# A change to a kernel

A Trainium2 kernel in raw Bass. Each change is traced through the code before it is run; then its result is given, and at the end why.

## The inputs

From the reference program:

~~~python
kernel_name = 'mk_gps_d1_gnn_r8_305a37'
~~~

The reference program's inputs, by name, type and shape:

~~~text
x: float32 [12500, 256]
src: int32 [200000]
dst: int32 [200000]
L0_gnn_weight: float32 [256, 256]
L0_gnn_attn_l: float32 [4, 64]
L0_gnn_attn_r: float32 [4, 64]
L0_mix_Wq: float32 [256, 256]
L0_mix_Wk: float32 [256, 256]
L0_mix_Wv: float32 [256, 256]
L0_mix_Wm: float32 [256, 256]
L0_mix_W1: float32 [512, 512]
L0_mix_W2: float32 [512, 256]
L0_mix_g1: float32 [256]
L0_mix_b1: float32 [256]
L0_mix_g2: float32 [256]
L0_mix_b2: float32 [256]
L0_ffn_sW1: float32 [256, 256]
L0_ffn_sb1: float32 [256]
L0_ffn_sW2: float32 [256, 128]
L0_ffn_sb2: float32 [128]
L0_ffn_sW3: float32 [128, 256]
L0_ffn_sb3: float32 [256]
L0_ffn_eW1: float32 [4, 256, 128]
L0_ffn_eb1: float32 [4, 128]
L0_ffn_eW2: float32 [4, 128, 64]
L0_ffn_eb2: float32 [4, 64]
L0_ffn_eW3: float32 [4, 64, 256]
L0_ffn_eb3: float32 [4, 256]
L0_ffn_gW: float32 [256, 4]
L0_ffn_gb: float32 [4]
~~~

## The kernel

This version passes the check below. Parts that the changes do not touch are left out, as marked.

~~~python
from contextlib import ExitStack
import concourse.bass as bass
from concourse import mybir
F32 = mybir.dt.float32
F32R = mybir.dt.float32r
I32 = mybir.dt.int32
ALU = mybir.AluOpType
ACT = mybir.ActivationFunctionType
AXX = mybir.AxisListType.X
N_NODES = 12500
C = 256
HEADS, HEAD_CH = 4, 64
MIX_HEADS, MIX_CH = 8, 32
EXPERTS, TOPK = 4, 2
LN_EPS, ATT_EPS = 1e-5, 1e-6
P = 128
R = 125
T = 4
GR = R * T
NG = N_NODES // GR
CK = C // P
BANK = 512
XT_W = C + HEADS
XA_W = XT_W + HEADS
KX_W = C + 2
W_AT, W_TOTAL = {}, 0
# ... lines 27 to 30 left out
def gps_layer(nc, A):
    ctx = ExitStack()
    with ctx:
        def sb(name, shape, dt=F32, stack=ctx):
            return stack.enter_context(nc.sbuf_tensor(name, shape, dt))
        sems = {}
        def sem(name):
            if name not in sems:
                sems[name] = ctx.enter_context(nc.semaphore("s_" + name))
            return sems[name]
        def need(eng, name, count):
            if not (isinstance(count, int) and count <= 0):
                eng.wait_ge(sem(name), count)
        table_xt = nc.dram_tensor("table_xt", [N_NODES, XT_W], F32)
        table_al = nc.dram_tensor("table_al", [N_NODES, HEADS], F32)
# ... lines 46 to 63 left out
        b2_bc = sb("b2_bc", [R, C])
# ... lines 65 to 68 left out
        e2_bias = sb("e2_bias", [P, 2])
        gate_bias = sb("gate_bias", [P, 1])
        beats = sb("beats", [R, EXPERTS, 2, EXPERTS])
        neg_half = sb("neg_half", [R, T])
        eps = sb("eps", [R, T])
        gate_rows = sb("gate_rows", [R, T, P])
        rs1 = sb("rs1", [R, T])
        xb = [sb(f"xb{n}", [R, T, C]) for n in range(2)]
        bn = sb("bn", [R, T, 6])
        mv = [sb(f"mv_{n}", [R, T, 2]) for n in "xmyz"]
        rs = [sb(f"rs_{n}", [R, T]) for n in "xmyz"]
        nm = [sb(f"nm_{n}", [R, T]) for n in "xmyz"]
        veps = [sb(f"veps_{n}", [R, T]) for n in "xmyz"]
        nmean = [sb(f"nmean_{n}", [R, T]) for n in "xmyz"]
        LX, LM, LY, LZ = range(4)
        ctx1 = ExitStack()
        w_raw = sb("w_raw", [P, W_TOTAL], stack=ctx1)
        wk_raw = sb("wk_raw", [P, CK, C], stack=ctx1)
        wk_hi = sb("wk_hi", [P, CK, C], F32R, stack=ctx1)
        wk_lo = sb("wk_lo", [P, CK, C], F32R, stack=ctx1)
        wx_raw = sb("wx_raw", [P, CK, XA_W], stack=ctx1)
# ... lines 90 to 102 left out
        xn1 = [sb(f"xn1_{n}", [R, T, C], stack=ctx1) for n in range(2)]
# ... lines 104 to 115 left out
        row_n = sb("row_n", [R, T, C])
        row_z = sb("row_z", [R, T, C])
        base = sb("base", [R, T, C])
        xmid = [sb(f"xmid{n}", [R, T, C]) for n in range(2)]
# ... lines 120 to 134 left out
        e1_lo = sb("e1_lo", [P, 4, GR], F32R)
        s2_hi = sb("s2_hi", [P, GR], F32R)
        s2_lo = sb("s2_lo", [P, GR], F32R)
        relu = [sb(f"relu{n}", [P, 2, GR]) for n in range(3)]
        logits = sb("logits", [P, GR])
        idx = [sb(f"idx{n}", [R, 2, T], I32) for n in range(2)]
        xg = sb("xg", [R, T, XT_W])
        ag = sb("ag", [R, T, HEADS])
        soft = sb("soft", [R, 2, T, 4])
        soft_s = sb("soft_s", [R, 2, T])
        cmpb = sb("cmpb", [R, T, EXPERTS, 2, EXPERTS])
        rank = sb("rank", [R, T, EXPERTS])
        top_e = sb("top_e", [R, T, EXPERTS])
        top_s = sb("top_s", [R, T])
        top_hi = sb("top_hi", [R, T, EXPERTS], F32R)
        gateT = sb("gateT", [P, GR], F32R)
        gnn = sb("gnn", [R, T, HEAD_CH])
        psum = ctx.enter_context(nc.psum_tensor("psum", [P, 8, BANK], F32))
        def colT(b, n=None):
            return psum[:, b, 0:GR] if n is None else psum[:, b:b + n, 0:GR]
        def rowt(b, j, w=C):
            return psum[0:R, b + j // 2, (j % 2) * C:(j % 2) * C + w]
        def rows4(b):
            return psum[0:R, b:b + 2, :].rearrange("p b (j n) -> p (b j) n", j=2)
        def wslice(t, name, chunk, lo=0, n=None):
            at, cols = W_AT[name]
            at += chunk * cols + lo
            return t[:, at:at + (cols if n is None else n)]
        def split_mm(pe, out, w, x, first, last):
            (wh, wl), (xh, xl) = w, x
            pe.matmul(out, wh, xh, start=first, stop=False)
            pe.matmul(out, wh, xl, start=False, stop=False)
            return pe.matmul(out, wl, xh, start=False, stop=last)
        block = ctx.enter_context(nc.Block())
        def steps(eng, step, first, last):
            turns = (last - first) // 2
            with eng.Fori(first, first + 2 * turns, 2) as i:
                step(i, first % 2)
                step(i + 1, (first + 1) % 2)
            for i in range(first + 2 * turns, last):
                step(i, i % 2)
        def dma16(v, par):
            return 16 * (v // 2 + 1) if isinstance(v, int) else 8 * (v - par) + 16
        def load_idx(sp, v, par):
            sp.dma_start(idx[par][:, 0, :], src_rows[v]).then_inc(sem(f"idx{par}"), 16)
            sp.dma_start(idx[par][:, 1, :], dst_rows[v]).then_inc(sem(f"idx{par}"), 16)
        def wr(name, chunks):
            at, cols = W_AT[name]
            return w_raw[:, at:at + chunks * cols].rearrange("p (c n) -> p c n", c=chunks)
        def rows_of(name):
            return A[name].rearrange("(c p) n -> p c n", p=P)
        def column(name):
            return A[name].rearrange("(c p) -> p c", p=P)
# ... lines 188 to 217 left out
        def enter_phase2(eng):
            for name in ("p1_pe", "p1_act", "p1_dve", "p1_pool", "tables"):
                need(eng, name, 1)
        @block.sync
        def _(sp):
            def load_x(v, par, prefix):
                sp.dma_start(xb[par][:], x_rows[v]).then_inc(sem(f"{prefix}{par}"), 16)
            load_x(0, 0, "x")
            for to, of in first_loads:
                sp.dma_start(to, of).then_inc(sem("w_first"), 16)
            load_x(1, 1, "x")
            need(sp, "zeroed", 1)
            for to, of in later_loads:
                sp.dma_start(to, of, allow_slow_non_contiguous=True).then_inc(sem("w_later"), 16)
            def phase1(v, par, more=True):
                if more:
                    need(sp, "xn1", v + 1)
                    load_x(v + 2, par, "x")
                need(sp, "xts", 2 * (v + 1))
                sp.dma_start(xt_rows[v], xts[par][:, :, 0:XT_W]).then_inc(sem(f"tab{par}"), 16)
                sp.dma_start(al_rows[v], xts[par][:, :, XT_W:XA_W]).then_inc(sem(f"tab{par}"), 16)
            steps(sp, phase1, 0, NG - 3)
            for v in range(NG - 3, NG):
                phase1(v, v % 2, more=v + 2 < NG)
            need(sp, "xn1", NG)
            load_x(0, 0, "y")
            load_x(1, 1, "y")
            need(sp, "tab0", 32 * ((NG + 1) // 2))
            need(sp, "tab1", 32 * (NG // 2))
            sp.nop().then_inc(sem("tables"), 1)
            enter_phase2(sp)
            load_idx(sp, 0, 0)
            load_idx(sp, 1, 1)
            def phase2(i, par, a=True, c=True, more=True):
                if a and more:
                    need(sp, "gath", 128 * (i + 1))
                    load_idx(sp, i + 2, par)
                if c:
                    need(sp, "out", i - 1)
                    sp.dma_start(out_rows[i - 2], xmid[par][:]).then_inc(sem(f"st{par}"), 16)
                if a and more:
                    need(sp, "t", i + 1)
                    load_x(i + 2, par, "y")
            phase2(0, 0, c=False)
            phase2(1, 1, c=False)
            steps(sp, phase2, 2, NG - 2)
            for i in range(NG - 2, NG + 2):
                phase2(i, i % 2, a=i < NG, more=False)
            need(sp, "st0", 16 * ((NG + 1) // 2))
            need(sp, "st1", 16 * (NG // 2))
        @block.tensor
        def _(pe):
            def transposes(src, b, done):
                for c in range(CK):
                    for j in range(T):
                        last = pe.transpose(psum[:, b + c, j * R:(j + 1) * R], src[:, j, c * P:(c + 1) * P],
                                            ident[0:R, 0:R])
                last.then_inc(sem(done), 1)
            def tile(t, c, j):
                return t[:, c, j * R:(j + 1) * R]
            def p1_transpose(v, par):
                need(pe, "xn1", v + 1)
                need(pe, "x1T", v)
                transposes(xn1[par], 0, "x1t")
            def p1_k(v, par):
                need(pe, "x1T", v + 1)
                need(pe, "kf", v)
                for j in range(T):
                    for c in range(CK):
                        last = split_mm(pe, rowt(2, j), (tile(x1T_hi[par], c, j), tile(x1T_lo[par], c, j)),
                                        (wk_hi[:, c, :], wk_lo[:, c, :]), c == 0, c == CK - 1)
                last.then_inc(sem("k_mm"), 1)
            def p1_table(v, par, pair):
                need(pe, "xts", 2 * v + pair)
                for j in (2 * pair, 2 * pair + 1):
                    for c in range(CK):
                        last = split_mm(pe, psum[0:R, 4 + j % 2, 0:XA_W],
                                        (tile(x1T_hi[par], c, j), tile(x1T_lo[par], c, j)),
                                        (wx_hi[:, c, :], wx_lo[:, c, :]), c == 0, c == CK - 1)
                last.then_inc(sem("xt_mm"), 1)
            def p1_kx(v, par, pair, first=False, last=False):
                if pair == 0:
                    need(pe, "k_split", v + 1)
                    need(pe, "x_split", v + 1)
                for j in (2 * pair, 2 * pair + 1):
                    for q in range(CK):
                        end = split_mm(pe, psum[:, 6 + q, 0:KX_W],
                                       (k_hi[par][:, j, q * P:(q + 1) * P], k_lo[par][:, j, q * P:(q + 1) * P]),
                                       (xr_hi[par][:, j, :], xr_lo[par][:, j, :]),
                                       first and j == 0, last and j == T - 1)
                if pair == 1:
                    end.then_inc(sem("kx"), 1)
            def phase1(v, par, kx=True, more=True):
                p1_k(v, par)
                if more:
                    p1_transpose(v + 1, 1 - par)
                for pair in range(2):
                    p1_table(v, par, pair)
                    if kx:
                        p1_kx(v - 1, 1 - par, pair, first=isinstance(v, int) and v == 1)
# ... lines 318 to 347 left out
            def w1_part(half, o, b, x):
                for c in range(CK):
                    k = 2 * half + c
                    last = split_mm(pe, colT(b), (wslice(w_hi, "W1", k, o * P, P), wslice(w_lo, "W1", k, o * P, P)),
                                    (x[0][:, c, :], x[1][:, c, :]), k == 0, k == 3)
                return last
            def hidden(name, chunk, o, b, x, n=CK):
                for c in range(n):
                    last = split_mm(pe, colT(b), (wslice(w_hi, name, chunk + c, o * P, P),
                                                  wslice(w_lo, name, chunk + c, o * P, P)),
                                    (x[0][:, c, :], x[1][:, c, :]), c == 0, c == n - 1)
                return last
            def w2_pair(i, pair, c):
                if pair == 0:
                    need(pe, "h_lo", 2 * i)
                if c:
                    need(pe, *(("s1_relu", 2 * (i - 1)), ("e1_relu", 4 * (i - 2) + 1))[pair])
                for j in (2 * pair, 2 * pair + 1):
                    for k in range(4):
                        last = split_mm(pe, rowt(0, j), (tile(h_hi, k, j), tile(h_lo, k, j)),
                                        (wslice(w_hi, "W2", k), wslice(w_lo, "W2", k)), k == 0, k == 3)
                last.then_inc(sem("w2"), 1)
            def phase2(i, par, a=True, b=True, c=True):
                xT, mT, zT = (xT_hi, xT_lo), (mT_hi, mT_lo), (z_hi, z_lo)
                if b:
# ... lines 373 to 501 left out
        def _(act):
            def normalize(out, src, which, done):
                for j in range(T):
                    last = act.activation(out[:, j, :], src(j), ACT.Identity,
                                          bias=nm[which][:, j:j + 1], scale=rs[which][:, j:j + 1])
                last.then_inc(sem(done), 1)
            def p1_norm(v, par):
                need(act, "rs_x1", v + 1)
                need(act, "x1t", v - 1)
                need(act, "x_split", v - 1)
                normalize(xn1[par], lambda j: xb[par][:, j, :], LX, "xn1")
            def p1_copyT(v, par):
                need(act, "x1t", v + 1)
                need(act, "xt_mm", 2 * (v - 1))
                act.activation(x1T_hi[par][:], colT(0, 2), ACT.Copy).then_inc(sem("x1T_hi"), 1)
            def phase1(v, par, more=2):
                need(act, "k_mm", v + 1)
                need(act, "k_split", v)
                act.activation(kf[:], rows4(2), ACT.Exp).then_inc(sem("k_exp"), 1)
                if more >= 1:
                    p1_copyT(v + 1, 1 - par)
                for pair in range(2):
                    need(act, "xt_mm", 2 * v + pair + 1)
                    if pair == 0:
                        need(act, f"tab{par}", 2 * dma16(v - 2, par))
                    act.activation(xts[par][:, 2 * pair:2 * pair + 2, :], psum[0:R, 4:6, 0:XA_W],
                                   ACT.Copy).then_inc(sem("xts"), 1)
                if more >= 2:
                    p1_norm(v + 2, par)
# ... lines 531 to 554 left out
            act.nop().then_inc(sem("p1_act"), 1)
            def relu_split(out, hi, b, bias, count, mm, done):
                need(act, mm, count)
                act.activation(out, colT(b), ACT.Relu, bias=bias)
                act.activation(hi, colT(b), ACT.Relu, bias=bias).then_inc(sem(done), 1)
            def soft_part(a, c):
                return soft[:, 0 if c else 1:2 if a else 1, :, :]
            def phase2(i, par, a=True, b=True, c=True):
# ... lines 563 to 565 left out
                if c:
                    need(act, "rs_z", i - 1)
                    need(act, "zt", i - 2)
                    normalize(row_z, lambda j: xmid[par][:, j, :], LZ, "z_norm")
                if a:
                    need(act, "rs_x", i + 1)
                    if b:
                        need(act, "mt", i)
                    normalize(row_n, lambda j: xb[par][:, j, :], LX, "x_norm")
                if b:
                    need(act, "e2_lo", i - 2)
                for o in range(2):
                    if b:
                        relu_split(relu[0][:, o, :], h_hi[:, o, :], 4 + o, h_bias[:, o:o + 1],
                                   4 * (i - 1) + o + 1, "h_mm", "h_relu")
                    if c and o == 0:
                        need(act, "zt", i - 1)
                        act.activation(z_hi[:], colT(0, 2), ACT.Copy).then_inc(sem("z_hi"), 1)
# ... lines 584 to 605 left out
                if c:
                    for e in range(EXPERTS):
# ... lines 608 to 613 left out
                        if e == 1:
                            need(act, "gates", i - 1)
                            act.activation(top_e[:], soft[:, 0, :, :], ACT.Exp).then_inc(sem("top_exp"), 1)
                if a:
                    need(act, "dt", i + 1)
# ... lines 619 to 639 left out
            enter_phase2(act)
            phase2(0, 0, b=False, c=False)
            phase2(1, 1, c=False)
            phase2(2, 0)
            steps(act, phase2, 3, NG)
            phase2(NG, NG % 2, a=False)
            phase2(NG + 1, (NG + 1) % 2, a=False, b=False)
        @block.vector
        def _(dve):
            tt, ts, stt = dve.tensor_tensor, dve.tensor_scalar, dve.scalar_tensor_tensor
            def stats(tiles, src):
                for j in tiles:
                    dve.bn_stats(bn[:, j, :], src(j))
            def aggregate(which, done):
                dve.drain()
                for j in range(T):
                    last = dve.bn_aggr(mv[which][:, j, :], bn[:, j, :])
                last.then_inc(sem(done), 1)
            def p1_stats(v, par):
                dve.drain()
                need(dve, f"x{par}", dma16(v, par))
                need(dve, "rs_x1", v)
                stats(range(T), lambda j: xb[par][:, j, :])
                aggregate(LX, "mv_x1")
            p1_stats(0, 0)
            need(dve, "w_first", 16 * len(first_loads))
            dve.tensor_copy(wk_hi[:], wk_raw[:])
            for s in range(2):
                tt(attn_prod[:, s, :, :], wx_raw[:, :, 0:C],
                   attn_bc[:, s, :].unsqueeze(1).broadcast_to([P, CK, C]), ALU.mult)
            dve.drain()
            tt(wk_lo[:], wk_raw[:], wk_hi[:], ALU.subtract)
            for s in range(2):
                dve.reduce_sum(wx_raw[:, :, C + HEADS * s:C + HEADS * (s + 1)],
                               attn_prod[:, s, :, :].rearrange("p c (h d) -> p c h d", h=HEADS), AXX)
            dve.drain()
            dve.tensor_copy(wx_hi[:], wx_raw[:])
            dve.drain()
            tt(wx_lo[:], wx_raw[:], wx_hi[:], ALU.subtract).then_inc(sem("w_split1"), 1)
            p1_stats(1, 1)
            def p1_lowT(v, par):
                need(dve, "x1T_hi", v + 1)
                tt(x1T_lo[par][:], colT(0, 2), x1T_hi[par][:], ALU.subtract).then_inc(sem("x1T"), 1)
            def phase1(v, par, more=2):
                if more >= 2:
                    p1_stats(v + 2, par)
                need(dve, "kx", v - 1)
                need(dve, "xn1", v + 1)
                if isinstance(v, int) and v < 2:
                    need(dve, "xr_ones", 1)
                dve.tensor_copy(xr_hi[par][:, :, 0:C], xn1[par][:]).then_inc(sem("xr_hi"), 1)
                need(dve, "k_exp", v + 1)
                ts(kf[:], kf[:], 1.0, None, ALU.min)
                if more >= 1:
                    p1_lowT(v + 1, 1 - par)
                dve.drain()
                stt(kf[:], rows4(2), 1.0, kf[:], ALU.add, ALU.max).then_inc(sem("kf"), 1)
                dve.drain()
                dve.tensor_copy(k_hi[par][:], kf[:]).then_inc(sem("k_hi"), 1)
# ... lines 699 to 703 left out
            def small_constants():
# ... lines 705 to 725 left out
                dve.drain()
                ts(w2_nmean[:], w2_nmean[:], -1.0 / C, None, ALU.mult).then_inc(sem("w2_mean"), 1)
                tt(gate_w[:, :, EXPERTS:2 * EXPERTS], gw_raw[:], gate_w[:, :, 0:EXPERTS], ALU.subtract)
                tt(out_bias[64:64 + EXPERTS + 1, :], ob_raw[64:64 + EXPERTS + 1, :], ob_hi[64:64 + EXPERTS + 1, :],
                   ALU.subtract)
            def second_parts(n):
                need(dve, "w_hi", n + 1)
                lo, hi = plain_parts[n]
                tt(w_lo[:, lo:hi], w_raw[:, lo:hi], w_hi[:, lo:hi], ALU.subtract)
                if n == 1:
                    for k in range(4):
                        stt(wslice(w_lo, "W2", k), wslice(w_raw, "W2", k), w2_nmean[:, k:k + 1],
                            wslice(w_hi, "W2", k), ALU.add, ALU.subtract)
                if n == 2:
                    for c in range(CK):
                        stt(wslice(w_lo, "W1", 2 + c), wslice(w_raw, "W1", 2 + c), g1_col[:, c:c + 1],
                            wslice(w_hi, "W1", 2 + c), ALU.mult, ALU.subtract)
# ... lines 743 to 757 left out
            for q in range(CK):
                last = tt(kvT[:, q, :], psum[:, 4, q * P:(q + 1) * P], head_mask[:], ALU.mult)
            last.then_inc(sem("kvT"), 1)
            second_parts(2)
            need(dve, "g_hi", 1)
            tt(g_lo[:], psum[:, 5, :].rearrange("p (q n) -> p q n", q=CK), g_hi[:],
               ALU.subtract).then_inc(sem("g_split"), 1)
            dve.nop().then_inc(sem("p1_dve"), 1)
            def soft_chain_in(i, a, c):
                lt = psum[0:R, 4, :].rearrange("p (j n) -> p j n", j=T)
                if c:
                    need(dve, "ltt", i - 1)
                    dve.tensor_copy(soft[:, 0, :, :], lt[:, :, EXPERTS:2 * EXPERTS])
                if a:
                    need(dve, "gath", 128 * (i + 1))
                    tt(soft[:, 1, :, :], ag[:], xg[:, :, C:C + HEADS], ALU.add)
                dve.drain()
                if c:
                    tt(soft[:, 0, :, :], lt[:, :, 0:EXPERTS], soft[:, 0, :, :], ALU.add).then_inc(sem("l_read"), 1)
                if a:
                    stt(soft[:, 1, :, :], soft[:, 1, :, :], 0.01, soft[:, 1, :, :], ALU.mult, ALU.max)
                s, m = soft_views(a, c)
                dve.drain()
                dve.reduce_max(m, s, AXX)
                dve.drain()
                tt(s, s, m.unsqueeze(3).broadcast_to(s.shape), ALU.subtract).then_inc(sem("soft_sub"), 1)
            def soft_views(a, c):
                lo, hi = (0 if c else 1), (2 if a else 1)
                return soft[:, lo:hi, :, :], soft_s[:, lo:hi, :]
            def soft_chain_out(i, a, c):
                s, m = soft_views(a, c)
                need(dve, "soft_exp", i + 1)
                dve.reduce_sum(m, s, AXX)
                dve.drain()
                dve.reciprocal(m, m)
                dve.drain()
                last = tt(s, s, m.unsqueeze(3).broadcast_to(s.shape), ALU.mult)
                if c:
                    last.then_inc(sem("gates"), 1)
                dve.drain()
            def compare(i):
                g = soft[:, 0, :, :]
                for n, op in enumerate((ALU.is_ge, ALU.is_gt)):
                    tt(cmpb[:, :, :, n, :], g.unsqueeze(2).broadcast_to([R, T, EXPERTS, EXPERTS]),
                       g.unsqueeze(3).broadcast_to([R, T, EXPERTS, EXPERTS]), op)
                dve.drain()
                cm = cmpb[:].rearrange("p t e n j -> p t (e n j)")
                tt(cm, cm, beats[:].rearrange("p e n j -> p (e n j)").unsqueeze(1).broadcast_to(
                    [R, T, 2 * EXPERTS * EXPERTS]), ALU.mult)
                dve.drain()
                dve.reduce_sum(rank[:], cmpb[:].rearrange("p t e n j -> p t e (n j)"), AXX)
            def top_weights(i):
                dve.drain()
                need(dve, "top_exp", i - 1)
                need(dve, "gt", i - 2)
                stt(top_e[:], rank[:], float(TOPK), top_e[:], ALU.is_lt, ALU.mult)
                dve.drain()
                dve.reduce_sum(top_s[:], top_e[:], AXX)
                dve.drain()
                dve.reciprocal(top_s[:], top_s[:])
                dve.drain()
                tt(top_e[:], top_e[:], top_s[:].unsqueeze(2).broadcast_to([R, T, EXPERTS]), ALU.mult)
                dve.drain()
                dve.tensor_copy(top_hi[:], top_e[:])
                dve.drain()
                for at in (0, 64):
                    dve.tensor_copy(gate_rows[:, :, at:at + EXPERTS], top_hi[:])
                tt(gate_rows[:, :, 32:32 + EXPERTS], top_e[:], top_hi[:], ALU.subtract).then_inc(sem("gate_rows"), 1)
            def one_over_den(i):
                need(dve, "den", i + 1)
                ts(rden[:], psum[0:R, 6, 0:T * MIX_HEADS].rearrange("p (j h) -> p j h", j=T), ATT_EPS, None, ALU.add)
                dve.drain()
                dve.reciprocal(rden[:], rden[:])
                dve.drain()
                dve.tensor_copy(rden_hi[:], rden[:])
                dve.drain()
                dve.tensor_copy(den_rows[:, :, 0:MIX_HEADS], rden_hi[:])
                tt(den_rows[:, :, 32:32 + MIX_HEADS], rden[:], rden_hi[:], ALU.subtract).then_inc(sem("den_rows"), 1)
            def graph_layer(i):
                need(dve, "base", i)
                for h in range(HEADS):
                    for j in range(T):
                        part = xg[:, j, h * HEAD_CH:(h + 1) * HEAD_CH]
                        al = soft[:, 1, j, h:h + 1]
                        if h == 0:
                            last = ts(gnn[:, j, :], part, al, nm[LX][:, j:j + 1], ALU.mult, ALU.add)
                        else:
                            last = stt(gnn[:, j, :], part, al, gnn[:, j, :], ALU.mult, ALU.add)
                    if h == HEADS - 1:
                        last.then_inc(sem("gnn"), 1)
                    dve.drain()
            def phase2(i, par, a=True, b=True, c=True):
                if b:
                    need(dve, "mT_hi", i)
                    tt(mT_lo[:], colT(0, 2), mT_hi[:], ALU.subtract).then_inc(sem("mT"), 1)
                if a:
                    dve.drain()
                    need(dve, f"y{par}", dma16(i, par))
                    need(dve, "rs_x", i)
                    stats(range(T), lambda j: xb[par][:, j, :])
                    aggregate(LX, "mv_x")
                if c:
                    need(dve, "z_hi", i - 1)
                    tt(z_lo[:], colT(0, 2), z_hi[:], ALU.subtract).then_inc(sem("zT"), 1)
                if a:
                    need(dve, "xT_hi", i + 1)
                    tt(xT_lo[:], colT(2, 2), xT_hi[:], ALU.subtract).then_inc(sem("xT"), 1)
                if a or c:
                    soft_chain_in(i, a, c)
                    soft_chain_out(i, a, c)
                if c:
                    compare(i)
                if a:
                    need(dve, "q_exp", i + 1)
                    ts(qf[:], qf[:], 1.0, None, ALU.min)
                    dve.drain()
                    stt(qf[:], colT(6, 2), 1.0, qf[:], ALU.add, ALU.max).then_inc(sem("q"), 1)
                if c:
                    top_weights(i)
                if a:
                    one_over_den(i)
                    graph_layer(i)
                if b:
                    need(dve, "w2", 2 * i - 1)
                    need(dve, "rs_y", i - 1)
                    stats((0, 1), lambda j: rowt(0, j))
                if a:
                    need(dve, "dx", i + 1)
                    tt(qf[:], qf[:], colT(6, 2), ALU.mult).then_inc(sem("q_den"), 1)
                if b:
                    need(dve, "w2", 2 * i)
                    stats((2, 3), lambda j: rowt(0, j))
                    aggregate(LY, "mv_y")
                if a:
                    need(dve, "qz_hi", i + 1)
                    tt(z_lo[:], qf[:], z_hi[:], ALU.subtract).then_inc(sem("qz"), 1)
                if b:
                    need(dve, "rs_y", i)
                    need(dve, f"st{1 - par}", dma16(i - 3, 1 - par))
                    for j in range(T):
                        last = stt(xmid[1 - par][:, j, :], rowt(0, j), rs[LY][:, j:j + 1], g2_bc[:],
                                   ALU.mult, ALU.mult)
                    last.then_inc(sem("y"), 1)
                if c:
                    need(dve, "e2_relu", 2 * (i - 1))
                    need(dve, "gb", i - 1)
                    tt(relu[0][:], relu[0][:], colT(4, 2), ALU.mult).then_inc(sem("e2g"), 1)
                if a:
                    dve.drain()
                    need(dve, "rs_m", i)
                    for pair in range(2):
                        need(dve, "m_mm", 2 * i + pair + 1)
                        stats((2 * pair, 2 * pair + 1), lambda j: rowt(6, j))
                    aggregate(LM, "mv_m")
                if c:
                    need(dve, "e2_hi", i - 1)
                    tt(h_lo[:, 0:2, :], relu[0][:], h_hi[:, 0:2, :], ALU.subtract).then_inc(sem("e2_lo"), 1)
                if b:
                    dve.drain()
                    need(dve, "base", i)
                    tt(xmid[1 - par][:], xmid[1 - par][:], base[:], ALU.add).then_inc(sem("xmid"), 1)
                    dve.drain()
                    need(dve, "rs_z", i - 1)
                    stats(range(T), lambda j: xmid[1 - par][:, j, :])
                    aggregate(LZ, "mv_z")
                if a:
                    dve.drain()
                    for j in range(T):
                        last = stt(base[:, j, :], xb[par][:, j, :], rs1[:, j:j + 1], b2_bc[:], ALU.mult, ALU.add)
                    last.then_inc(sem("t"), 1)
                if c:
                    need(dve, "out_mm", i - 1)
                    tt(xmid[par][:], xmid[par][:], rows4(2), ALU.add).then_inc(sem("out"), 1)
            enter_phase2(dve)
            need(dve, "masks", 1)
            phase2(0, 0, b=False, c=False)
            phase2(1, 1, c=False)
            phase2(2, 0)
            steps(dve, phase2, 3, NG)
            phase2(NG, NG % 2, a=False)
            phase2(NG + 1, (NG + 1) % 2, a=False, b=False)
        @block.gpsimd
        def _(pool):
            ptt, pts = pool.tensor_tensor, pool.tensor_scalar
            def rstd(which, mvs, count, done, plus_one=False):
                need(pool, mvs, count)
                ptt(veps[which][:], mv[which][:, :, 1], eps[:], ALU.add)
                pts(nmean[which][:], mv[which][:, :, 0], -1.0, None, ALU.mult)
                pool.drain()
                ptt(rs[which][:], veps[which][:], neg_half[:], ALU.pow)
                pool.drain()
                if plus_one:
                    pts(rs1[:], rs[which][:], 1.0, None, ALU.add)
                ptt(nm[which][:], nmean[which][:], rs[which][:], ALU.mult).then_inc(sem(done), 1)
            pool.memset(ident[:], 0.0)
            pool.memset(neg_half[:], -0.5)
            pool.memset(eps[:], LN_EPS)
            pool.drain()
            pool.affine_select(out=ident[:], in_=ident[:], compare_op=ALU.not_equal, fill=1.0, base=0,
                               pattern=[[-1, P]], channel_multiplier=1).then_inc(sem("ident"), 1)
            rstd(LX, "mv_x1", 1, "rs_x1")
            pool.memset(ew2_raw, 0.0)
            pool.memset(gate_bias[:], 0.0)
            pool.memset(gate_w[:].bitcast(F32), 0.0)
            pool.memset(out_bias[:].bitcast(F32), 0.0).then_inc(sem("zeroed"), 1)
            for n in range(2):
                pool.memset(xr_hi[n][:, :, C:C + 1].bitcast(F32), 1.0)
                pool.memset(xr_hi[n][:, :, C + 1:C + 2].bitcast(F32), 0.0)
                last = pool.memset(xr_lo[n][:, :, C:C + 2].bitcast(F32), 0.0)
            last.then_inc(sem("xr_ones"), 1)
            def p1_rstd(v):
                need(pool, "xn1", v)
                rstd(LX, "mv_x1", v + 1, "rs_x1")
            def phase1(v, par, more=True):
                if more:
                    p1_rstd(v + 2)
                need(pool, "xr_hi", v + 1)
                need(pool, "kx", v - 1)
                ptt(xr_lo[par][:, :, 0:C], xn1[par][:], xr_hi[par][:, :, 0:C], ALU.subtract).then_inc(sem("x_split"), 1)
                need(pool, "k_hi", v + 1)
                ptt(k_lo[par][:], kf[:], k_hi[par][:], ALU.subtract).then_inc(sem("k_split"), 1)
            p1_rstd(1)
            phase1(0, 0)
            pool.memset(beats[:], 1.0)
            pool.memset(gate_rows[:], 0.0)
            pool.memset(den_rows[:], 0.0)
            pool.drain()
            for at in (0, 64):
                pool.memset(gate_rows[:, :, at + EXPERTS:at + EXPERTS + 1], 1.0)
            for n, sign in ((0, 1), (1, -1)):
                last = pool.affine_select(out=beats[:, :, n, :], in_=beats[:, :, n, :], compare_op=ALU.is_gt, fill=0.0,
                                          base=0, pattern=[[sign, EXPERTS], [-sign, EXPERTS]], channel_multiplier=0)
            last.then_inc(sem("masks"), 1)
            phase1(1, 1)
            steps(pool, phase1, 2, NG - 3)
            for v in range(NG - 3, NG):
                phase1(v, v % 2, more=v + 2 < NG)
            pool.nop().then_inc(sem("p1_pool"), 1)
            def low(out, src, hi, done):
                ptt(out, src, hi, ALU.subtract).then_inc(sem(done), 1)
            def phase2(i, par, a=True, b=True, c=True):
                if a:
                    need(pool, f"idx{par}", 2 * dma16(i, par))
                    need(pool, "t", i)
                    need(pool, "gnn", i)
                    rstd(LX, "mv_x", i + 1, "rs_x", plus_one=True)
                    for j in range(T):
                        pool.indirect_dma_start(xg[:, j, :], None, table_xt.ap(), bass.IndirectOffsetOnAxis(
                            idx[par][:, 1, j:j + 1], 0)).then_inc(sem("gath"), 16)
                        pool.indirect_dma_start(ag[:, j, :], None, table_al.ap(), bass.IndirectOffsetOnAxis(
                            idx[par][:, 0, j:j + 1], 0)).then_inc(sem("gath"), 16)
                if b:
                    for n in range(2):
                        need(pool, "h_relu", 4 * (i - 1) + 2 * n + 2)
                        low(h_lo[:, 2 * n:2 * n + 2, :], relu[n][:], h_hi[:, 2 * n:2 * n + 2, :], "h_lo")
                if c:
                    need(pool, "s1_relu", 2 * (i - 1))
                    low(s1_lo[:], relu[2][:], s1_hi[:], "s1_lo")
                if b:
                    need(pool, "t", i)
                    need(pool, "gnn", i)
                    bv = base[:].rearrange("p j (h d) -> p j h d", h=HEADS)
                    ptt(bv, bv, gnn[:].unsqueeze(2).broadcast_to([R, T, HEADS, HEAD_CH]),
                        ALU.add).then_inc(sem("base"), 1)
                if c:
                    for n in range(2):
                        need(pool, "e1_relu", 4 * (i - 2) + 2 * n + 2)
                        low(e1_lo[:, 2 * n:2 * n + 2, :], relu[n][:], e1_hi[:, 2 * n:2 * n + 2, :], "e1_lo")
                if b:
                    need(pool, "y", i - 1)
                    rstd(LY, "mv_y", i, "rs_y")
                if c:
                    need(pool, "s2_relu", i - 1)
                    low(s2_lo[:], relu[2][:, 0, :], s2_hi[:], "s2_lo")
                if a:
                    need(pool, "m_norm", i)
                    rstd(LM, "mv_m", i + 1, "rs_m")
                if b:
                    need(pool, "z_norm", i - 1)
                    rstd(LZ, "mv_z", i, "rs_z")
            enter_phase2(pool)
            phase2(0, 0, b=False, c=False)
            phase2(1, 1, c=False)
            phase2(2, 0)
            steps(pool, phase2, 3, NG)
            phase2(NG, NG % 2, a=False)
            phase2(NG + 1, (NG + 1) % 2, a=False, b=False)
_INS = ["x", "src", "dst", "L0_gnn_weight", "L0_gnn_attn_l", "L0_gnn_attn_r", "L0_mix_Wq", "L0_mix_Wk", "L0_mix_Wv",
        "L0_mix_Wm", "L0_mix_W1", "L0_mix_W2", "L0_mix_g1", "L0_mix_b1", "L0_mix_g2", "L0_mix_b2", "L0_ffn_sW1",
        "L0_ffn_sb1", "L0_ffn_sW2", "L0_ffn_sb2", "L0_ffn_sW3", "L0_ffn_sb3", "L0_ffn_eW1", "L0_ffn_eb1",
        "L0_ffn_eW2", "L0_ffn_eb2", "L0_ffn_eW3", "L0_ffn_eb3", "L0_ffn_gW", "L0_ffn_gb"]
def kernel(**inputs):
# ... lines 1050 to 1054 left out
    for name in _INS:
        a = np.ascontiguousarray(inputs[name])
        arrays[f"in_{name}"] = a
        aps[name] = nc.dram_tensor(f"in_{name}", a.shape, mybir.dt.from_np(a.dtype), kind="ExternalInput").ap()
    aps["out"] = nc.dram_tensor("out_0", (N_NODES, C), F32, kind="ExternalOutput").ap()
# ... lines 1060 to 1063 left out
~~~

## The check

Each version is built for the chip and then run in the instruction-level simulator with its race detector on. The run must end, and the outputs must be finite and agree with the reference within bounds. A version can fail by a data race, a semaphore race, a deadlock, NaN or inf, wrong values, a read of memory that it has not written, or a refusal by the build. The simulator fills memory that was never written with NaN and refuses most reads of bytes that still belong to an earlier tile.

## Change 1, to the kernel above

~~~diff
--- before.py
+++ after.py
@@ -72,15 +72,15 @@
         neg_half = sb("neg_half", [R, T])
         eps = sb("eps", [R, T])
         gate_rows = sb("gate_rows", [R, T, P])
-        rs1 = sb("rs1", [R, T])
+        rs1 = [sb(f"rs1_{n}", [R, T]) for n in range(2)]
         xb = [sb(f"xb{n}", [R, T, C]) for n in range(2)]
-        bn = sb("bn", [R, T, 6])
-        mv = [sb(f"mv_{n}", [R, T, 2]) for n in "xmyz"]
-        rs = [sb(f"rs_{n}", [R, T]) for n in "xmyz"]
-        nm = [sb(f"nm_{n}", [R, T]) for n in "xmyz"]
-        veps = [sb(f"veps_{n}", [R, T]) for n in "xmyz"]
-        nmean = [sb(f"nmean_{n}", [R, T]) for n in "xmyz"]
-        LX, LM, LY, LZ = range(4)
+        bn = [sb(f"bn_{n}", [R, T, 6]) for n in "xmyz"]
+        mv = [sb(f"mv_{n}", [R, T, 2]) for n in "xmyzv"]
+        rs = [sb(f"rs_{n}", [R, T]) for n in "xmyzv"]
+        nm = [sb(f"nm_{n}", [R, T]) for n in "xmyzv"]
+        veps = [sb(f"veps_{n}", [R, T]) for n in "xmyzv"]
+        nmean = [sb(f"nmean_{n}", [R, T]) for n in "xmyzv"]
+        LX, LM, LY, LZ = (0, 4), 1, 2, 3
         ctx1 = ExitStack()
         w_raw = sb("w_raw", [P, W_TOTAL], stack=ctx1)
         wk_raw = sb("wk_raw", [P, CK, C], stack=ctx1)
@@ -138,8 +138,8 @@
         relu = [sb(f"relu{n}", [P, 2, GR]) for n in range(3)]
         logits = sb("logits", [P, GR])
         idx = [sb(f"idx{n}", [R, 2, T], I32) for n in range(2)]
-        xg = sb("xg", [R, T, XT_W])
-        ag = sb("ag", [R, T, HEADS])
+        xg = [sb(f"xg{n}", [R, T, XT_W]) for n in range(2)]
+        ag = [sb(f"ag{n}", [R, T, HEADS]) for n in range(2)]
         soft = sb("soft", [R, 2, T, 4])
         soft_s = sb("soft_s", [R, 2, T])
         cmpb = sb("cmpb", [R, T, EXPERTS, 2, EXPERTS])
@@ -509,7 +509,7 @@
                 need(act, "rs_x1", v + 1)
                 need(act, "x1t", v - 1)
                 need(act, "x_split", v - 1)
-                normalize(xn1[par], lambda j: xb[par][:, j, :], LX, "xn1")
+                normalize(xn1[par], lambda j: xb[par][:, j, :], LX[par], "xn1")
             def p1_copyT(v, par):
                 need(act, "x1t", v + 1)
                 need(act, "xt_mm", 2 * (v - 1))
@@ -571,7 +571,7 @@
                     need(act, "rs_x", i + 1)
                     if b:
                         need(act, "mt", i)
-                    normalize(row_n, lambda j: xb[par][:, j, :], LX, "x_norm")
+                    normalize(row_n, lambda j: xb[par][:, j, :], LX[par], "x_norm")
                 if b:
                     need(act, "e2_lo", i - 2)
                 for o in range(2):
@@ -647,20 +647,20 @@
         @block.vector
         def _(dve):
             tt, ts, stt = dve.tensor_tensor, dve.tensor_scalar, dve.scalar_tensor_tensor
-            def stats(tiles, src):
+            def stats(which, tiles, src):
                 for j in tiles:
-                    dve.bn_stats(bn[:, j, :], src(j))
+                    dve.bn_stats(bn[which % 4][:, j, :], src(j))
             def aggregate(which, done):
                 dve.drain()
                 for j in range(T):
-                    last = dve.bn_aggr(mv[which][:, j, :], bn[:, j, :])
+                    last = dve.bn_aggr(mv[which][:, j, :], bn[which % 4][:, j, :])
                 last.then_inc(sem(done), 1)
             def p1_stats(v, par):
                 dve.drain()
                 need(dve, f"x{par}", dma16(v, par))
-                need(dve, "rs_x1", v)
-                stats(range(T), lambda j: xb[par][:, j, :])
-                aggregate(LX, "mv_x1")
+                need(dve, "rs_x1", v - 1)
+                stats(LX[par], range(T), lambda j: xb[par][:, j, :])
+                aggregate(LX[par], "mv_x1")
             p1_stats(0, 0)
             need(dve, "w_first", 16 * len(first_loads))
             dve.tensor_copy(wk_hi[:], wk_raw[:])
@@ -763,14 +763,14 @@
             tt(g_lo[:], psum[:, 5, :].rearrange("p (q n) -> p q n", q=CK), g_hi[:],
                ALU.subtract).then_inc(sem("g_split"), 1)
             dve.nop().then_inc(sem("p1_dve"), 1)
-            def soft_chain_in(i, a, c):
+            def soft_chain_in(i, par, a, c):
                 lt = psum[0:R, 4, :].rearrange("p (j n) -> p j n", j=T)
                 if c:
                     need(dve, "ltt", i - 1)
                     dve.tensor_copy(soft[:, 0, :, :], lt[:, :, EXPERTS:2 * EXPERTS])
                 if a:
                     need(dve, "gath", 128 * (i + 1))
-                    tt(soft[:, 1, :, :], ag[:], xg[:, :, C:C + HEADS], ALU.add)
+                    tt(soft[:, 1, :, :], ag[par][:], xg[par][:, :, C:C + HEADS], ALU.add)
                 dve.drain()
                 if c:
                     tt(soft[:, 0, :, :], lt[:, :, 0:EXPERTS], soft[:, 0, :, :], ALU.add).then_inc(sem("l_read"), 1)
@@ -833,29 +833,31 @@
                 dve.drain()
                 dve.tensor_copy(den_rows[:, :, 0:MIX_HEADS], rden_hi[:])
                 tt(den_rows[:, :, 32:32 + MIX_HEADS], rden[:], rden_hi[:], ALU.subtract).then_inc(sem("den_rows"), 1)
-            def graph_layer(i):
-                need(dve, "base", i)
+            def x_stats(v, par):
+                need(dve, f"y{par}", dma16(v, par))
+                need(dve, "rs_x", v - 1)
+                stats(LX[par], range(T), lambda j: xb[par][:, j, :])
+                aggregate(LX[par], "mv_x")
+            def graph_layer(v, par):
+                dve.drain()
+                need(dve, "base", v)
                 for h in range(HEADS):
                     for j in range(T):
-                        part = xg[:, j, h * HEAD_CH:(h + 1) * HEAD_CH]
+                        part = xg[par][:, j, h * HEAD_CH:(h + 1) * HEAD_CH]
                         al = soft[:, 1, j, h:h + 1]
                         if h == 0:
-                            last = ts(gnn[:, j, :], part, al, nm[LX][:, j:j + 1], ALU.mult, ALU.add)
+                            last = ts(gnn[:, j, :], part, al, nm[LX[par]][:, j:j + 1], ALU.mult, ALU.add)
                         else:
                             last = stt(gnn[:, j, :], part, al, gnn[:, j, :], ALU.mult, ALU.add)
                     if h == HEADS - 1:
                         last.then_inc(sem("gnn"), 1)
                     dve.drain()
-            def phase2(i, par, a=True, b=True, c=True):
+            def phase2(i, par, a=True, b=True, c=True, more=True):
                 if b:
                     need(dve, "mT_hi", i)
                     tt(mT_lo[:], colT(0, 2), mT_hi[:], ALU.subtract).then_inc(sem("mT"), 1)
-                if a:
-                    dve.drain()
-                    need(dve, f"y{par}", dma16(i, par))
-                    need(dve, "rs_x", i)
-                    stats(range(T), lambda j: xb[par][:, j, :])
-                    aggregate(LX, "mv_x")
+                if b:
+                    graph_layer(i - 1, 1 - par)
                 if c:
                     need(dve, "z_hi", i - 1)
                     tt(z_lo[:], colT(0, 2), z_hi[:], ALU.subtract).then_inc(sem("zT"), 1)
@@ -863,7 +865,7 @@
                     need(dve, "xT_hi", i + 1)
                     tt(xT_lo[:], colT(2, 2), xT_hi[:], ALU.subtract).then_inc(sem("xT"), 1)
                 if a or c:
-                    soft_chain_in(i, a, c)
+                    soft_chain_in(i, par, a, c)
                     soft_chain_out(i, a, c)
                 if c:
                     compare(i)
@@ -876,17 +878,18 @@
                     top_weights(i)
                 if a:
                     one_over_den(i)
-                    graph_layer(i)
+                if a and more:
+                    x_stats(i + 1, 1 - par)
                 if b:
                     need(dve, "w2", 2 * i - 1)
                     need(dve, "rs_y", i - 1)
-                    stats((0, 1), lambda j: rowt(0, j))
+                    stats(LY, (0, 1), lambda j: rowt(0, j))
                 if a:
                     need(dve, "dx", i + 1)
                     tt(qf[:], qf[:], colT(6, 2), ALU.mult).then_inc(sem("q_den"), 1)
                 if b:
                     need(dve, "w2", 2 * i)
-                    stats((2, 3), lambda j: rowt(0, j))
+                    stats(LY, (2, 3), lambda j: rowt(0, j))
                     aggregate(LY, "mv_y")
                 if a:
                     need(dve, "qz_hi", i + 1)
@@ -903,11 +906,10 @@
                     need(dve, "gb", i - 1)
                     tt(relu[0][:], relu[0][:], colT(4, 2), ALU.mult).then_inc(sem("e2g"), 1)
                 if a:
-                    dve.drain()
                     need(dve, "rs_m", i)
                     for pair in range(2):
                         need(dve, "m_mm", 2 * i + pair + 1)
-                        stats((2 * pair, 2 * pair + 1), lambda j: rowt(6, j))
+                        stats(LM, (2 * pair, 2 * pair + 1), lambda j: rowt(6, j))
                     aggregate(LM, "mv_m")
                 if c:
                     need(dve, "e2_hi", i - 1)
@@ -918,36 +920,38 @@
                     tt(xmid[1 - par][:], xmid[1 - par][:], base[:], ALU.add).then_inc(sem("xmid"), 1)
                     dve.drain()
                     need(dve, "rs_z", i - 1)
-                    stats(range(T), lambda j: xmid[1 - par][:, j, :])
+                    stats(LZ, range(T), lambda j: xmid[1 - par][:, j, :])
                     aggregate(LZ, "mv_z")
                 if a:
                     dve.drain()
                     for j in range(T):
-                        last = stt(base[:, j, :], xb[par][:, j, :], rs1[:, j:j + 1], b2_bc[:], ALU.mult, ALU.add)
+                        last = stt(base[:, j, :], xb[par][:, j, :], rs1[par][:, j:j + 1], b2_bc[:], ALU.mult, ALU.add)
                     last.then_inc(sem("t"), 1)
                 if c:
                     need(dve, "out_mm", i - 1)
                     tt(xmid[par][:], xmid[par][:], rows4(2), ALU.add).then_inc(sem("out"), 1)
             enter_phase2(dve)
             need(dve, "masks", 1)
+            x_stats(0, 0)
             phase2(0, 0, b=False, c=False)
             phase2(1, 1, c=False)
             phase2(2, 0)
-            steps(dve, phase2, 3, NG)
+            steps(dve, phase2, 3, NG - 1)
+            phase2(NG - 1, (NG - 1) % 2, more=False)
             phase2(NG, NG % 2, a=False)
             phase2(NG + 1, (NG + 1) % 2, a=False, b=False)
         @block.gpsimd
         def _(pool):
             ptt, pts = pool.tensor_tensor, pool.tensor_scalar
-            def rstd(which, mvs, count, done, plus_one=False):
+            def rstd(which, mvs, count, done, plus_one=None):
                 need(pool, mvs, count)
                 ptt(veps[which][:], mv[which][:, :, 1], eps[:], ALU.add)
                 pts(nmean[which][:], mv[which][:, :, 0], -1.0, None, ALU.mult)
                 pool.drain()
                 ptt(rs[which][:], veps[which][:], neg_half[:], ALU.pow)
                 pool.drain()
-                if plus_one:
-                    pts(rs1[:], rs[which][:], 1.0, None, ALU.add)
+                if plus_one is not None:
+                    pts(plus_one[:], rs[which][:], 1.0, None, ALU.add)
                 ptt(nm[which][:], nmean[which][:], rs[which][:], ALU.mult).then_inc(sem(done), 1)
             pool.memset(ident[:], 0.0)
             pool.memset(neg_half[:], -0.5)
@@ -955,7 +959,7 @@
             pool.drain()
             pool.affine_select(out=ident[:], in_=ident[:], compare_op=ALU.not_equal, fill=1.0, base=0,
                                pattern=[[-1, P]], channel_multiplier=1).then_inc(sem("ident"), 1)
-            rstd(LX, "mv_x1", 1, "rs_x1")
+            rstd(LX[0], "mv_x1", 1, "rs_x1")
             pool.memset(ew2_raw, 0.0)
             pool.memset(gate_bias[:], 0.0)
             pool.memset(gate_w[:].bitcast(F32), 0.0)
@@ -965,18 +969,18 @@
                 pool.memset(xr_hi[n][:, :, C + 1:C + 2].bitcast(F32), 0.0)
                 last = pool.memset(xr_lo[n][:, :, C:C + 2].bitcast(F32), 0.0)
             last.then_inc(sem("xr_ones"), 1)
-            def p1_rstd(v):
-                need(pool, "xn1", v)
-                rstd(LX, "mv_x1", v + 1, "rs_x1")
+            def p1_rstd(v, par):
+                need(pool, "xn1", v - 1)
+                rstd(LX[par], "mv_x1", v + 1, "rs_x1")
             def phase1(v, par, more=True):
                 if more:
-                    p1_rstd(v + 2)
+                    p1_rstd(v + 2, par)
                 need(pool, "xr_hi", v + 1)
                 need(pool, "kx", v - 1)
                 ptt(xr_lo[par][:, :, 0:C], xn1[par][:], xr_hi[par][:, :, 0:C], ALU.subtract).then_inc(sem("x_split"), 1)
                 need(pool, "k_hi", v + 1)
                 ptt(k_lo[par][:], kf[:], k_hi[par][:], ALU.subtract).then_inc(sem("k_split"), 1)
-            p1_rstd(1)
+            p1_rstd(1, 1)
             phase1(0, 0)
             pool.memset(beats[:], 1.0)
             pool.memset(gate_rows[:], 0.0)
@@ -993,19 +997,20 @@
             for v in range(NG - 3, NG):
                 phase1(v, v % 2, more=v + 2 < NG)
             pool.nop().then_inc(sem("p1_pool"), 1)
+            def rs_of_x(v, par):
+                need(pool, f"idx{par}", 2 * dma16(v, par))
+                need(pool, "t", v - 1)
+                need(pool, "gnn", v - 1)
+                rstd(LX[par], "mv_x", v + 1, "rs_x", plus_one=rs1[par])
+            def gathers(v, par, tiles):
+                for j in tiles:
+                    pool.indirect_dma_start(xg[par][:, j, :], None, table_xt.ap(), bass.IndirectOffsetOnAxis(
+                        idx[par][:, 1, j:j + 1], 0)).then_inc(sem("gath"), 16)
+                    pool.indirect_dma_start(ag[par][:, j, :], None, table_al.ap(), bass.IndirectOffsetOnAxis(
+                        idx[par][:, 0, j:j + 1], 0)).then_inc(sem("gath"), 16)
             def low(out, src, hi, done):
                 ptt(out, src, hi, ALU.subtract).then_inc(sem(done), 1)
-            def phase2(i, par, a=True, b=True, c=True):
-                if a:
-                    need(pool, f"idx{par}", 2 * dma16(i, par))
-                    need(pool, "t", i)
-                    need(pool, "gnn", i)
-                    rstd(LX, "mv_x", i + 1, "rs_x", plus_one=True)
-                    for j in range(T):
-                        pool.indirect_dma_start(xg[:, j, :], None, table_xt.ap(), bass.IndirectOffsetOnAxis(
-                            idx[par][:, 1, j:j + 1], 0)).then_inc(sem("gath"), 16)
-                        pool.indirect_dma_start(ag[:, j, :], None, table_al.ap(), bass.IndirectOffsetOnAxis(
-                            idx[par][:, 0, j:j + 1], 0)).then_inc(sem("gath"), 16)
+            def phase2(i, par, a=True, b=True, c=True, more=True):
                 if b:
                     for n in range(2):
                         need(pool, "h_relu", 4 * (i - 1) + 2 * n + 2)
@@ -1023,12 +1028,17 @@
                     for n in range(2):
                         need(pool, "e1_relu", 4 * (i - 2) + 2 * n + 2)
                         low(e1_lo[:, 2 * n:2 * n + 2, :], relu[n][:], e1_hi[:, 2 * n:2 * n + 2, :], "e1_lo")
+                if a and more:
+                    rs_of_x(i + 1, 1 - par)
+                    gathers(i + 1, 1 - par, (0, 1))
                 if b:
                     need(pool, "y", i - 1)
                     rstd(LY, "mv_y", i, "rs_y")
                 if c:
                     need(pool, "s2_relu", i - 1)
                     low(s2_lo[:], relu[2][:, 0, :], s2_hi[:], "s2_lo")
+                if a and more:
+                    gathers(i + 1, 1 - par, (2, 3))
                 if a:
                     need(pool, "m_norm", i)
                     rstd(LM, "mv_m", i + 1, "rs_m")
@@ -1036,10 +1046,13 @@
                     need(pool, "z_norm", i - 1)
                     rstd(LZ, "mv_z", i, "rs_z")
             enter_phase2(pool)
+            rs_of_x(0, 0)
+            gathers(0, 0, range(T))
             phase2(0, 0, b=False, c=False)
             phase2(1, 1, c=False)
             phase2(2, 0)
-            steps(pool, phase2, 3, NG)
+            steps(pool, phase2, 3, NG - 1)
+            phase2(NG - 1, (NG - 1) % 2, more=False)
             phase2(NG, NG % 2, a=False)
             phase2(NG + 1, (NG + 1) % 2, a=False, b=False)
 _INS = ["x", "src", "dst", "L0_gnn_weight", "L0_gnn_attn_l", "L0_gnn_attn_r", "L0_mix_Wq", "L0_mix_Wk", "L0_mix_Wv",
~~~

### Trace

1. Hunks in order.
- Buffers: `rs1` becomes two; `bn` becomes four, one per kind; `mv`, `rs`, `nm`, `veps`, `nmean` gain a fifth member; `LX = (0, 4)`; `xg` and `ag` become two each.
- ACT: both `normalize` calls take `LX[par]`.
- DVE phase 1: `stats` takes `which`; `p1_stats` waits on `rs_x1` at `v - 1` instead of `v`.
- DVE phase 2: `soft_chain_in` takes `par`; the x statistics become `x_stats`, one tile early; `graph_layer(i - 1)` moves to the head of the next trip; the drain before the LM statistics goes; the last full trip is peeled.
- Pool: `p1_rstd` waits on `xn1` at `v - 1`; rstd and gathers of tile i+1 move into trip i, gathers in two halves.

2. Space and names. Growth per partition: `xg` 4·260·4 = 4160 bytes, `ag` 64, `bn` 288, `rs1` 16, the statistics 96, about 4.6 KB. The total cannot be formed, since many allocations are left out. Hidden uses of `xg`, `bn` or `LX` cannot be checked either; every printed use was converted.

3. Phase 1 slots. Tile v writes `mv[LX[v%2]]`, last read by rstd(v-2). `need(dve, "rs_x1", v - 1)` covers rstd(v-2). Tile 2 waits for 1, tile 24 for 23. Pool's `need(pool, "xn1", v - 1)` means ACT has normalised tile v-2, the last reader of `rs` and `nm` in that slot. `bn[0]` is shared by both slots (0 % 4 and 4 % 4), but `p1_stats` begins with `dve.drain()`. `p1_rstd(v + 2, par)` has the right parity. This closes.

4. Phase 2 entry. `x_stats(0, 0)` follows `enter_phase2(dve)`, so no phase 1 reader of slot 0 remains. Its `y0` wait is 16, `mv_x` becomes 1, Pool computes `rs1[0]` and gathers tile 0 after `idx0` reaches 32. Each of the eight gathers adds 16, giving 128, which trip 0 awaits.

5. Can the `gath` wait be met by the wrong DMAs? Gathers i+1 are issued in Pool trip i, while DVE and SP wait for 128·(i+1). The Trainium skill on DMA warns that two DMAs in flight on one semaphore can satisfy a wait early. In front of them, `rs_of_x(i + 1)` waits `mv_x` ≥ i+2. That comes from `x_stats(i + 1)` in DVE trip i, after `soft_chain_in(i)` has already waited for `gath` 128·(i+1). So tile i has fully landed before tile i+1 adds anything. For i=0: `mv_x` 2 follows `gath` 128. SP's equal wait can then only see that true count. Closed by the `mv_x` wait.

6. Index buffers. SP reloads `idx[par]` for i+2 after `gath` 128·(i+1), when gathers i have finished reading it. Tile i+1's indices were loaded in SP trip i-1 after `gath` 128·i, from Pool trip i-2. No circle.

7. Overwriting `xg`, `nm`, `rs1`. Tile i+1 reuses the slots of tile i-1. `need(pool, "gnn", v - 1)` with v=i+1 waits for i, which `graph_layer(i - 1)` raises in DVE trip i. `need(pool, "t", v - 1)` waits for t = i, the reader of `rs1` for tile i-1. `ag` of tile i-1 was read in trip i-1. ACT's read of `rs`/`nm` for tile i-1 precedes its `xT_hi` i, which DVE saw before giving `mv_x` i+2.

8. Delayed `graph_layer`. Its alphas in `soft[:, 1]` come from trip i-1 and must survive: `soft_chain_in(i)` overwrites them only after `graph_layer`, whose last row ends in `dve.drain()`. It opens with a drain. `need(dve, "base", v)` with v=i-1 protects `gnn` from Pool's previous base add. Pool's next add needs `gnn` i and `t` i, then raises `base` to i, which DVE awaits before xmid and before rewriting `base`.

9. Freshness on DVE. `graph_layer(i - 1)` reads `nm` from rs_x i; DVE earlier waited for `xT_hi` i, which follows ACT's wait on `rs_x` i. The `t` loop reads `rs1[par]`, ordered by `xT_hi` i+1.

10. Removed drains. The old ones guarded the common `bn`. Now LM uses `bn[1]`, LY `bn[2]`, LZ `bn[3]`, x `bn[0]`; each reuse is a trip later with many drains between, and `aggregate` still drains before reading. In `h_lo` the read of `relu[0]` still waits for `e2_hi`, downstream of `e2g`.

11. Did ACT lose an order? `rs_x` i+1 now fires in Pool trip i-1 before `s2_lo` there, so ACT's trip-i writes of `relu[2]` no longer get that order from `rs_x`. ACT's `need(act, "rs_z", i - 1)` comes first: rs_z i-1 is the last Pool operation of trip i-1, after `s2_lo`. For i<2 there is no `s2_lo`. `e1_lo` precedes `rs_of_x`, so `relu[1]` stays covered.
Pool's `h_lo` write formerly followed `t` i; it now follows `h_relu`, behind ACT's `e2_lo` i-2 wait, which covers DVE's last write there.

12. Deadlock. Pool's new wait `mv_x` i+2 sits before `rs_y`, whose `mv_y` comes later in the same DVE trip, so Pool already waited for a later point. DVE's path to `x_stats(i + 1)` needs gathers i, `rs_x` i and the load of x i+1 (SP, `t` i, `out` i-2): all earlier trips. The PE lines are partly left out, but the printed Pool results `h_lo`, `s1_lo` and `e1_lo` precede the new wait.

13. Loop ends. With NG = 25, `steps(…, 3, 24)` runs 3 to 22 in ten turns, then 23; trip 24 has `more=False`; trip 25 has b and runs `graph_layer(24, 0)`; trip 26 does not. `mv_x` ends at 25, `gath` at 3200. The symbolic `dma16(i+1, 1-par)` gives 8(i+par)+16: 32 for tile 2 and for tile 3, correct.

14. Weighing. No fault is found. The riskiest access is the early gather of tile i+1 on the shared `gath` count and reused slot; `mv_x` i+2 and `gnn` i close it. What remains is unseen space and hidden lines. The forecast is a pass.

Verdict before the run: it passes the check (chance of passing: 85 in 100).

### Result

The version passed the check.

## Why change 1 passed

A near version failed with a data race:

~~~text
RaceCondition: Single-core race (core 0)
WRITE(bn) without proper synchronization with prior op READ(bn) which is DVE instruction #457, but this WRITE is only synchronized with DVE instructions through #456.
Prior Instruction I-3378 : DVE BNStatsAggregate out=[dt.float32@mv_x_set:[[8, 125], [1, 2]]] in=[dt.float32@bn_set:[[24, 125], [1, 6]]] 
Current Instruction I-3383 : DVE BNStats wait:S[s_w2]>=1 out=[dt.float32@bn_set:[[24, 125], [1, 6]]] in=[dt.float32@psum_set:[[4096, 125], [1, 256]]] 
~~~

From that version to this one (the hunks that bear on the fault; 4 others are left out):

~~~diff
--- before.py
+++ after.py
@@ -75,5 +75,5 @@
         rs1 = [sb(f"rs1_{n}", [R, T]) for n in range(2)]
         xb = [sb(f"xb{n}", [R, T, C]) for n in range(2)]
-        bn = sb("bn", [R, T, 6])
+        bn = [sb(f"bn_{n}", [R, T, 6]) for n in "xmyz"]
         mv = [sb(f"mv_{n}", [R, T, 2]) for n in "xmyzv"]
         rs = [sb(f"rs_{n}", [R, T]) for n in "xmyzv"]
@@ -648,11 +648,11 @@
         def _(dve):
             tt, ts, stt = dve.tensor_tensor, dve.tensor_scalar, dve.scalar_tensor_tensor
-            def stats(tiles, src):
+            def stats(which, tiles, src):
                 for j in tiles:
-                    dve.bn_stats(bn[:, j, :], src(j))
+                    dve.bn_stats(bn[which % 4][:, j, :], src(j))
             def aggregate(which, done):
                 dve.drain()
                 for j in range(T):
-                    last = dve.bn_aggr(mv[which][:, j, :], bn[:, j, :])
+                    last = dve.bn_aggr(mv[which][:, j, :], bn[which % 4][:, j, :])
                 last.then_inc(sem(done), 1)
             def p1_stats(v, par):
@@ -835,8 +835,7 @@
                 tt(den_rows[:, :, 32:32 + MIX_HEADS], rden[:], rden_hi[:], ALU.subtract).then_inc(sem("den_rows"), 1)
             def x_stats(v, par):
-                dve.drain()
                 need(dve, f"y{par}", dma16(v, par))
                 need(dve, "rs_x", v - 1)
-                stats(range(T), lambda j: xb[par][:, j, :])
+                stats(LX[par], range(T), lambda j: xb[par][:, j, :])
                 aggregate(LX[par], "mv_x")
             def graph_layer(v, par):
@@ -885,5 +884,5 @@
                     need(dve, "w2", 2 * i - 1)
                     need(dve, "rs_y", i - 1)
-                    stats((0, 1), lambda j: rowt(0, j))
+                    stats(LY, (0, 1), lambda j: rowt(0, j))
                 if a:
                     need(dve, "dx", i + 1)
~~~

The weakest place is the new order in DVE trip i. `x_stats(i + 1, 1 - par)` ends with `bn_aggr`, and the LY `bn_stats` follow with only `need(dve, "w2", 2 * i - 1)` and `need(dve, "rs_y", i - 1)` between. Neither wait covers DVE's own aggregates. In the kernel before the change, drains stood there, such as the one closing each row of `graph_layer`.

The near version has this order with one `bn`. Its message names a `BNStatsAggregate` writing `mv_x_set` and reading `bn_set`, then a `BNStats` from `psum_set` that waits for `s_w2`>=1. That wait is trip 1, so the pair is `x_stats(2, 0)` and LY's `stats((0, 1), …)`. The write was ordered only through DVE #456, the read being #457. The drain that opened the near version's `x_stats` came too early to help.

Here `bn[which % 4]` gives x `bn[0]` and LY `bn[2]`, so the pair shares no bytes. Reuse of one buffer has drains between, which is why the phase 2 drains before the x and LM statistics could go.

The deciding rule, from the message, is that DVE program order alone does not order a write after an earlier DVE read. The Trainium skill reports a same-engine read-after-write hazard but no measurement of this write-after-read; harm on the chip is not run.

The trace in hindsight. The forecast was right. Step 10 decided it: it gave each kind its own `bn`, found drains between reuses and kept the drain inside `aggregate`. It did not single out the x-to-LY neighbours that fail in the near version, and step 14 ranked the shared `gath` count as riskier.

The space sum recounts to 4624 bytes, and NG = 25 gives ten turns and a final `gath` of 3200.

Steps 7, 9, 10, 11 and 12 lean partly on left-out ACT or PE lines. The pass settles, for the simulator, the doubts about space and hidden uses of the renamed buffers.

To carry over. When a block of DVE instructions that shares a scratch buffer is moved, check its new neighbours on that engine: the next write needs a drain, or a wait that covers the last read, after that read, or else a separate buffer.
